# A change to a kernel

A Trainium2 kernel in raw Bass. Each change is traced through the code before it is run; then its result is given, and at the end why.

## The kernel

This version passes the check below. Parts that the changes do not touch are left out, as marked.

~~~python
from contextlib import ExitStack
import concourse.bass as bass
from concourse import mybir
from concourse.alu_op_type import AluOpType as ALU
FP32 = mybir.dt.float32
F32R = mybir.dt.float32r
ACT = mybir.ActivationFunctionType
AX = mybir.AxisListType
P = 128
B, T, C = 16, 112, 256
L, F = 4, 1024
CB = C // P
G = 4
GROUPS = B // G
STEPS = L * GROUPS
# ... lines 16 to 25 left out
S = 375
# ... lines 27 to 46 left out
def logits_out(act, out, g, tiles):
    act.activation(g["logit"][:, :, tiles.start:tiles.stop, :].rearrange("p w k e -> p k w e"),
                   out[:, 0:len(tiles) * 2 * E].rearrange("p (k w e) -> p k w e", w=2, e=E), ACT.Copy)\
# ... lines 50 to 52 left out
def load_half(engine, raw, io, e, h, loaded):
    f = slice(h * FB * P, (h + 1) * FB * P)
# ... lines 55 to 63 left out
def rwkv_phase(nc, g, io):
    ctx = ExitStack()
    with ctx:
        def sb(name, shape, dt=FP32):
            return ctx.enter_context(nc.sbuf_tensor(name, shape, dt))
# ... lines 69 to 73 left out
        stage = g["stage"]
# ... lines 75 to 88 left out
        shift = {k: sb(f"shift{k}", [T, G]) for k in (1, 2)}
        h = {1: sb("h1", [P, CB, G, T1]), 2: sb("h2", [P, CB, G, T1])}
        mixed = {n: sb("mix_" + n, [P, CB, G, T]) for n in ("k", "v", "r", "cr")}
        kp = sb("kp", [P, CB, G, T1])
        v = sb("v", [P, CB, G, T])
        th = sb("th", [P, CB, G, T])
        pp = sb("pp", [P, CB, G, T1])
        reset = sb("reset", [P, G, T1])
        decay = sb("decay", [P, CB, G, T1])
        dp, dk = sb("dp", [P, CB, G, T]), sb("dk", [P, CB, G, T])
        diff = dk
        rw = [sb(f"rw{i}", [P, CB, G, T]) for i in range(2)]
        eu = sb("eu", [P, CB, G, T])
        e1b, e2b = sb("e1b", [P, CB, G, T1]), sb("e2b", [P, CB, G, T1])
        lnden, rec = e2b[:, :, :, 1:T1], e1b[:, :, :, 1:T1]
        aa = sb("aa", [P, CB, G, T1])
        bb = sb("bb", [P, CB, G, T1])
        ckh = sb("ckh", [P, CB, G * T], F32R)
        with nc.sbuf_tensor("mix_ck", [P, CB, G, T], FP32) as t:
            mixed["ck"] = t
        ckl = sb("ckl", [P, CB, G * T], F32R)
        with nc.sbuf_tensor("kf", [P, FT, G * T], FP32) as t:
            kf = [t[:, 2 * j:2 * j + 2] for j in range(FT // 2)]
        t = sb("kfl", [P, FT, G * T], F32R)
        kfl = [t[:, 2 * j:2 * j + 2] for j in range(FT // 2)]
        kfh = sb("kfh", [P, FT, G * T], F32R)
        cth = sb("cth", [T, G, C])
        pair = [ctx.enter_context(nc.psum_tensor(f"pair{i}", [P, 2, 512], FP32)) for i in range(4)]
        params_in = sem("params_in")
        x_in = [sem(f"x_in{c}") for c in range(GROUPS)]
        wexp_done, w_ready = sem("wexp_done"), sem("w_ready")
        w_in = {n: sem("w_in_" + n) for n in ("k", "v", "r", "o", "cr")}
        stage_in, whi_ready, wlo_ready = sem("stage_in"), sem("whi_ready"), sem("wlo_ready")
        const_set = sem("const_set")
        lnstat = {k: sem(f"lnstat{k}") for k in (0, 1, 2)}
        lnlog = {k: sem(f"lnlog{k}") for k in (0, 1, 2)}
        lny0 = {k: sem(f"lny0{k}") for k in (0, 1, 2)}
        xn_ready = {k: sem(f"xn_ready{k}") for k in (1, 2)}
        turned = {k: sem(f"turned{k}") for k in (1, 2)}
        h_ready = {k: sem(f"h_ready{k}") for k in (1, 2)}
        shift_ready = {k: sem(f"shift_ready{k}") for k in (1, 2)}
        mix1_ready, mix2_ready, past_ready = sem("mix1_ready"), sem("mix2_ready"), sem("past_ready")
        ckh_ready, ckl_ready = sem("ckh_ready"), sem("ckl_ready")
        kvr_done, k_out, v_out, th_ready = sem("kvr_done"), sem("k_out"), sem("v_out"), sem("th_ready")
        arg_ready, side_ready, exp_ready = sem("arg_ready"), sem("side_ready"), sem("exp_ready")
        den_ready, num_ready, denlog, rec_ready = sem("den_ready"), sem("num_ready"), sem("denlog"), sem("rec_ready")
        wkv_ready = sem("wkv_ready")
        wo_done = sem("wo_done")
        ck_done, relu_done, square_done = sem("ck_done"), sem("relu_done"), sem("square_done")
        kfh_ready, kfl_ready = sem("kfh_ready"), sem("kfl_ready")
        cr_done, cth_ready = sem("cr_done"), sem("cth_ready")
        cv_done, cq_done, x_done = sem("cv_done"), sem("cq_done"), sem("x_done")
        dve_step = sem("dve_step")
        KVR = (1, 2, 0)
        HIDDEN = (1, 0, 2, 1)
        def valid(m):
            return 0 <= m < STEPS
        block = ctx.enter_context(nc.Block())
        @block.gpsimd
        def _(pool):
            for t in (h[1], h[2], e1b, e2b, aa):
                pool.memset(t[:, :, :, 0:1], 0.0).then_inc(const_set, 1)
            pool.memset(kp[:, :, :, 0:1], NEVER).then_inc(const_set, 1)
            pool.memset(eps[:], EPS).then_inc(const_set, 1)
            pool.memset(most[:], MOST).then_inc(const_set, 1)
            pool.memset(reset[:], 0.0).then_inc(const_set, 1)
            pool.memset(ident[:], 0.0).then_inc(const_set, 1)
            pool.wait_ge(const_set, 10)
# ... lines 157 to 162 stand in the diff
            for c in range(GROUPS):
                sp.dma_start(x[:, c * G:(c + 1) * G, :], xv[:, c * G:(c + 1) * G, :]).then_inc(x_in[c], 16)
                if c == 0:
                    sp.dma_start(ln0w[:], io["ln0_w"].partition_broadcast(T)).then_inc(params_in, 16)
                    sp.dma_start(ln0b[:], io["ln0_b"].partition_broadcast(T)).then_inc(params_in, 16)
                    sp.dma_start(prm[:, :, :, 0:NPRM_IN], io["prm"]).then_inc(params_in, 16)
            uses = (("k", wk, kvr_done, 3), ("v", wv, kvr_done, 3), ("r", wr, kvr_done, 3), ("o", wo, wo_done, 1),
                    ("cr", wcr, cr_done, 1))
            def load_stage(l, name):
                n = 2 * l + (name == "cv")
                if n:
                    sp.wait_ge(whi_ready, n)
                    sp.wait_ge(wlo_ready, n)
                w = io["w_" + name][l].rearrange("p b c -> p (b c)")
                sp.dma_start(stage[:, 0:w.shape[1]], w).then_inc(stage_in, 16)
            for l in range(STEPS // GROUPS):
                if l:
                    load_stage(l, "ck")
                for n, tile, used, per in uses:
                    if l:
                        sp.wait_ge(used, per * GROUPS * l)
                    w = io["w_" + n][l].rearrange("p b c -> p (b c)")
                    sp.dma_start(tile[:].rearrange("p b c -> p (b c)"), w).then_inc(w_in[n], 16)
                    if l == 0 and n == "r":
                        load_stage(l, "ck")
                load_stage(l, "cv")
            sp.dma_start(g["wkv"][:], io["wkv"]).then_inc(g["wkv_in"], 16)
            load_context(sp, io, g["ct"], g["ct_in"], 0)
        @block.vector
        def _(dve):
            steps = [0]
            def did(ins):
                ins.then_inc(dve_step, 1)
                steps[0] += 1
                return steps[0]
            def after(n):
                dve.wait_ge(dve_step, n)
            def chunk(m):
                c = m % GROUPS
                return x[:, c * G:(c + 1) * G, :]
            def param(m, b, name):
                return prm[:, m // GROUPS, b, PRM[name]:PRM[name] + 1]
            def stats(k, xc):
                for i in range(G // 2):
                    dve.bn_stats(st[k][:, i, :], xc[:, 2 * i:2 * i + 2, :].rearrange("p g c -> p c g"))\
                        .then_inc(lnstat[k], 1)
            def rsqrt(k, m):
                dve.wait_ge(lny0[k], m + 1)
                after(did(dve.tensor_tensor(yy[k][:], y0[k][:], y0[k][:], ALU.mult)))
                after(did(dve.scalar_tensor_tensor(yy[k][:], m2[k], C * EPS, yy[k][:], ALU.add, ALU.mult)))
                after(did(dve.scalar_tensor_tensor(rstd[k][:], yy[k][:], -3.0 * C, y0[k][:], ALU.add, ALU.mult)))
            def normalise(k, xc):
                for i in range(G):
                    n = did(dve.tensor_scalar(xc[:, i, :], xc[:, i, :], mean[k][:, i:i + 1], rstd[k][:, i:i + 1],
                                              ALU.subtract, ALU.mult))
                return n
            def set_shift(k):
                dve.scalar_tensor_tensor(shift[k][:], mean[k], -1.0, rstd[k][:], ALU.mult, ALU.mult)\
                    .then_inc(shift_ready[k], 1)
            def first_norm(m):
                xc = chunk(m)
                dve.wait_ge(x_in[m], 16)
                stats(0, xc)
                rsqrt(0, m)
                after(normalise(0, xc))
                dve.wait_ge(params_in, 48)
                n = did(dve.scalar_tensor_tensor(xc, xc, UNIT, ln0w[:].unsqueeze(1).broadcast_to([T, G, C]),
                                                 ALU.mult, ALU.mult))
                after(n)
                after(did(dve.tensor_tensor(xc, xc, ln0b[:].unsqueeze(1).broadcast_to([T, G, C]), ALU.add)))
            def difference(m):
# ... lines 234 to 236 left out
                return did(dve.tensor_tensor(tokens(diff), at(h[1], 1), at(h[1], 0), ALU.subtract))
            def mix1(m):
                after(difference(m))
                for name, mu in zip(("k", "v", "r"), ("tmk", "tmv", "tmr")):
                    for b in range(CB):
                        dve.scalar_tensor_tensor(mixed[name][:, b], diff[:, b], param(m, b, mu),
                                                 h[1][:, b, :, 0:T], ALU.mult, ALU.add).then_inc(mix1_ready, 1)
            def mix2(m, i, name, mu):
                for b in range(CB):
                    dve.wait_ge(past_ready, 2 * CB * m + CB * i + b + 1)
                    dve.scalar_tensor_tensor(mixed[name][:, b], h[2][:, b, :, 1:T1], param(m, b, mu),
                                             mixed[name][:, b], ALU.mult, ALU.add).then_inc(mix2_ready, 1)
            def flat(t):
                return t[:].rearrange("p b g t -> p (b g t)")
            def at(t, first):
                return t[:, :, :, first:first + T].rearrange("p b g t -> p (b g) t")
            def tokens(t):
                return t[:].rearrange("p b g t -> p (b g) t")
            def wkv_arguments(m):
                n = 0
                if m % GROUPS == 0:
                    for b in range(CB):
                        n = did(dve.tensor_scalar(decay[:, b], reset[:], param(m, b, "w"), None, ALU.add))
                    after(n)
                dve.wait_ge(k_out, m + 1)
                n = did(dve.tensor_tensor_scan(flat(pp), flat(decay), flat(kp), 0.0, ALU.add, ALU.max))
                du = rw[m % 2]
                after(n)
                dve.tensor_tensor(tokens(dp), at(pp, 0), at(pp, 1), ALU.subtract).then_inc(arg_ready, 1)
                dve.tensor_tensor(tokens(dk), at(kp, 1), at(pp, 1), ALU.subtract).then_inc(arg_ready, 1)
                for b in range(CB):
                    dve.scalar_tensor_tensor(du[:, b], kp[:, b, :, 1:T1], param(m, b, "u"),
                                             pp[:, b, :, 0:T], ALU.add, ALU.subtract).then_inc(arg_ready, 1)
            def wkv_sums(m):
                dve.wait_ge(exp_ready, 4 * m + 3)
                did(dve.tensor_tensor_scan(flat(bb), flat(e1b), flat(e2b), 0.0, ALU.mult, ALU.add))
                dve.wait_ge(v_out, m + 1)
                n = did(dve.tensor_tensor(at(aa, 1), at(e2b, 1), tokens(v), ALU.mult))
                after(n)
                did(dve.tensor_tensor_scan(flat(aa), flat(e1b), flat(aa), 0.0, ALU.mult, ALU.add))
            def wkv_denominator(m):
                dve.wait_ge(exp_ready, 4 * m + 4)
                dve.tensor_tensor(tokens(dp), tokens(eu), at(bb, 0), ALU.add).then_inc(den_ready, 1)
            def wkv_numerator(m):
                du = rw[m % 2]
                after(did(dve.tensor_tensor(tokens(dk), tokens(eu), tokens(v), ALU.mult)))
                n = did(dve.tensor_tensor(tokens(du), tokens(dk), at(aa, 0), ALU.add))
                dve.wait_ge(th_ready, m + 1)
                after(n)
                dve.scalar_tensor_tensor(du[:], th[:], 1.0, du[:], ALU.add, ALU.mult).then_inc(num_ready, 1)
            def wkv_out(m):
                dve.wait_ge(rec_ready, m + 1)
                dve.wait_ge(mix1_ready, 6 * min(m + 2, STEPS))
                if m:
                    dve.wait_ge(mix2_ready, 4 * m)
                after(did(dve.tensor_tensor(tokens(dk), tokens(dp), at(e1b, 1), ALU.mult)))
                n = did(dve.scalar_tensor_tensor(tokens(dk), tokens(dk), 2.0, at(e1b, 1), ALU.subtract, ALU.mult))
                dve.wait_ge(num_ready, m + 1)
                after(n)
                dve.scalar_tensor_tensor(tokens(rw[m % 2]), tokens(rw[m % 2]), -0.5, tokens(dk), ALU.mult, ALU.mult)\
                    .then_inc(wkv_ready, 1)
            def add_wkv(m):
                xc = chunk(m)
                dve.wait_ge(wo_done, m + 1)
                return did(dve.tensor_tensor(xc.rearrange("p (i g) c -> p i (g c)", i=2),
                                             xc.rearrange("p (i g) c -> p i (g c)", i=2), pair[0][0:T], ALU.add))
            def low_ck(m):
                dve.wait_ge(ckh_ready, m + 1)
                dve.tensor_tensor(ckl[:], mixed["ck"][:].rearrange("p b g t -> p b (g t)"), ckh[:], ALU.subtract)\
                    .then_inc(ckl_ready, 1)
            def low_kf(m, j):
                dve.wait_ge(kfh_ready, FT // 2 * m + j + 1)
                dve.tensor_tensor(kfl[j], kf[j], kfh[:, 2 * j:2 * j + 2], ALU.subtract)\
                    .then_inc(kfl_ready, 1)
            def low_weights(n, tile, high, used, count):
# ... lines 312 to 318 stand in the diff
                    if i == 0:
                        dve.wait_ge(cth_ready, m + 1)
                    dve.wait_ge(cv_done, 2 * m + i + 1)
# ... lines 322 to 334 stand in the diff
            dve.tensor_scalar(prm[:, :, :, pw:pw + 1], prm[:, :, :, pw:pw + 1], -1.0, None, ALU.mult).then_inc(w_ready, 1)
            for name in ("ln1w", "ln2w"):
                p = PRM[name]
                dve.tensor_scalar(prm[:, :, :, p:p + 1], prm[:, :, :, p:p + 1], UNIT, None, ALU.mult).then_inc(w_ready, 1)
            for name, mu in (("pmk", "cmk"), ("pmr", "cmr")):
                p, c = PRM[name], PRM[mu]
                dve.tensor_scalar(prm[:, :, :, p:p + 1], prm[:, :, :, c:c + 1], -1.0, 1.0, ALU.mult, ALU.add)\
                    .then_inc(w_ready, 1)
            dve.wait_ge(w_ready, 5)
            first_norm(0)
            for s in range(-3, STEPS + 1):
                if valid(s):
                    after(add_wkv(s))
                    stats(2, chunk(s))
                if valid(s - 1):
                    low_kf(s - 1, 3)
                if valid(s + 1):
                    wkv_denominator(s + 1)
                if valid(s):
                    rsqrt(2, s)
                    set_shift(2)
                if valid(s + 1):
                    wkv_numerator(s + 1)
                if valid(s + 2):
                    mix1(s + 2)
                if valid(s):
                    mix2(s, 0, "cr", "cmr")
                if valid(s - 1):
# ... lines 363 to 388 stand in the diff
                    wkv_sums(s + 2)
                if valid(s):
                    if s % GROUPS == 0:
# ... lines 392 to 397 stand in the diff
        def _(act):
            def param(m, b, name):
                return prm[:, m // GROUPS, b, PRM[name]:PRM[name] + 1]
            def padded(t):
                return t.rearrange("p (g t) -> p g t", t=T)
            def rsqrt0(k, m):
                act.wait_ge(lnstat[k], G // 2 * (m + 1))
                act.activation(lnv[k][:], m2[k], ACT.Ln, bias=eps[0:T, :], scale=1.0 / C).then_inc(lnlog[k], 1)
                act.wait_ge(lnlog[k], m + 1)
                act.activation(y0[k][:], lnv[k][:], ACT.Exp, scale=-0.5).then_inc(lny0[k], 1)
            def norm_out(k, m, banks, w, b_):
                for b in range(CB):
                    act.wait_ge(turned[k], CB * m + b + 1)
                    act.activation(h[k][:, b, :, 1:T1], padded(banks[:, b, 0:G * T]), ACT.Identity,
                                   bias=param(m, b, b_), scale=param(m, b, w)).then_inc(h_ready[k], 1)
            def past(m, i, name, mu):
                act.wait_ge(h_ready[2], CB * (m + 1))
                if m:
                    act.wait_ge(*((cr_done, m) if name == "cr" else (ck_done, 4 * m)))
                for b in range(CB):
                    act.activation(mixed[name][:, b], h[2][:, b, :, 0:T], ACT.Copy, scale=param(m, b, mu))\
                        .then_inc(past_ready, 1)
            def normalise(k, m):
                act.wait_ge(shift_ready[k], m + 1)
                xc = x[:, (m % GROUPS) * G:(m % GROUPS + 1) * G, :]
                for i in range(G):
                    ins = act.activation(xn[k][:, i, :], xc[:, i, :], ACT.Identity, bias=shift[k][:, i:i + 1],
                                         scale=rstd[k][:, i:i + 1])
                ins.then_inc(xn_ready[k], 1)
            def out(m, which, dst, done, func=ACT.Copy, scale=1.0):
                act.wait_ge(kvr_done, 3 * m + which + 1)
                act.activation(dst, pair[KVR[which]][:, :, 0:G * T].rearrange("p b (g t) -> p b g t", t=T), func,
                               scale=scale).then_inc(done, 1)
            def high_ck(m):
                act.wait_ge(mix2_ready, 4 * m + 4)
                act.activation(ckh[:], mixed["ck"][:].rearrange("p b g t -> p b (g t)"), ACT.Copy).then_inc(ckh_ready, 1)
            def hidden(m, j):
                act.wait_ge(ck_done, 4 * m + j + 1)
                if m and j == 0:
                    act.wait_ge(cv_done, 2 * m)
                t = kf[j]
                act.activation(t, pair[HIDDEN[j]][:, :, 0:G * T], ACT.Relu).then_inc(relu_done, 1)
                act.wait_ge(relu_done, 4 * m + j + 1)
                act.activation(t, t, ACT.Square).then_inc(square_done, 1)
                act.wait_ge(square_done, 4 * m + j + 1)
                act.activation(kfh[:, 2 * j:2 * j + 2], t, ACT.Copy).then_inc(kfh_ready, 1)
            def high_weights(n, tile, used, count):
# ... lines 445 to 451 stand in the diff
                    for b in range(CB):
                        act.activation(e1b[:, b, :, 1:T1], dp[:, b], ACT.Exp, bias=param(m, b, "w"))\
                            .then_inc(exp_ready, 1)
                elif what == 1:
                    act.activation(e2b[:, :, :, 1:T1], dk[:], ACT.Exp).then_inc(exp_ready, 1)
                else:
                    act.activation(eu[:], rw[m % 2][:], ACT.Relu, bias=most[:], scale=-1.0).then_inc(side_ready, 1)
                    act.wait_ge(side_ready, m + 1)
                    act.activation(eu[:], eu[:], ACT.Exp, bias=most[:], scale=-1.0).then_inc(exp_ready, 1)
            def reciprocal0(m):
                act.wait_ge(den_ready, m + 1)
                act.activation(lnden, dp[:], ACT.Ln).then_inc(denlog, 1)
                act.wait_ge(denlog, m + 1)
                act.activation(rec, lnden, ACT.Exp, scale=-1.0).then_inc(rec_ready, 1)
# ... lines 466 to 472 stand in the diff
            act.wait_ge(params_in, 48)
            act.preload_act_table_set(LN_EXP)
            act.activation(prm[:, :, :, PRM["w"]:PRM["w"] + 1], prm[:, :, :, PRM["td"]:PRM["td"] + 1],
                           ACT.Exp).then_inc(wexp_done, 1)
            act.wait_ge(w_ready, 5)
            rsqrt0(0, 0)
            for s in range(-3, STEPS + 1):
                if valid(s + 1):
                    wkv_exp(s + 1, 2)
                if valid(s + 2):
                    normalise(1, s + 2)
                if valid(s):
                    rsqrt0(2, s)
                if valid(s + 1):
                    reciprocal0(s + 1)
                if valid(s + 2):
                    norm_out(1, s + 2, pair[2], "ln1w", "ln1b")
                if valid(s):
                    normalise(2, s)
                    norm_out(2, s, pair[0], "ln2w", "ln2b")
                    past(s, 0, "cr", "pmr")
                if s < 0:
                    rsqrt0(1, s + 3)
                if valid(s + 2):
                    out(s + 2, 0, kp[:, :, :, 1:T1], k_out)
                if valid(s):
                    past(s, 1, "ck", "pmk")
                    if s % GROUPS == 0:
                        l = s // GROUPS
                        high_weights(2 * l, wckh, ck_done, 4 * GROUPS * l)
                    high_ck(s)
                if valid(s + 2):
                    if s + 2:
                        act.wait_ge(num_ready, s + 2)
                    out(s + 2, 1, v[:], v_out)
                if valid(s + 2) or valid(s):
                    act.preload_act_table_set(EXP_TANH)
                if valid(s + 2):
                    out(s + 2, 2, th[:], th_ready, ACT.Tanh, 0.5)
                if valid(s):
                    gate(s)
                    if s % GROUPS == 0:
                        l = s // GROUPS
# ... lines 516 to 523 stand in the diff
                    hidden(s, 1)
# ... lines 525 to 530 stand in the diff
                    hidden(s, 2)
                    hidden(s, 3)
        @block.tensor
        def _(pe):
            pe.wait_ge(const_set, 12)
            def turn(k, m, banks):
                pe.wait_ge(xn_ready[k], m + 1)
                for b in range(CB):
                    for i in range(G):
                        ins = pe.transpose(banks[:, b, i * T:(i + 1) * T], xn[k][:, i, b * P:(b + 1) * P],
                                           ident[0:T, 0:T])
                    ins.then_inc(turned[k], 1)
            def project(m, which, w, src, name):
                pe.wait_ge(w_in[name], 16 * (m // GROUPS + 1))
                for o in range(CB):
                    for b in range(CB):
                        if o == 0:
                            pe.wait_ge(mix1_ready, 6 * m + CB * which + b + 1)
                        ins = pe.matmul(pair[KVR[which]][:, o, 0:G * T], w[:, b, o * P:(o + 1) * P],
                                        src[:, b].rearrange("p g t -> p (g t)"), start=b == 0, stop=b == CB - 1)
                ins.then_inc(kvr_done, 1)
            def tokens_out(banks, src, w, ready, count, waits):
                for i in range(G):
                    for b in range(CB):
                        if i == 0 and b < waits:
                            pe.wait_ge(ready, count + b + 1)
                        ins = pe.matmul(banks[0:T, i // 2, (i % 2) * C:(i % 2 + 1) * C], src[:, b, i, :], w[:, b, :],
                                        start=b == 0, stop=b == CB - 1)
                return ins
            def hidden(m, j):
                banks = pair[HIDDEN[j]]
                for i in range(2):
                    n = 0
                    o = (2 * j + i) * P
                    for w, a in ((wckh, ckh), (wckl, ckh), (wckh, ckl)):
                        if i == 0 and j == 0 and a is ckl:
                            pe.wait_ge(ckl_ready, m + 1)
                        for b in range(CB):
                            ins = pe.matmul(banks[:, i, 0:G * T], w[:, b * F + o:b * F + o + P], a[:, b, :],
                                            start=n == 0, stop=n == 3 * CB - 1)
                            n += 1
                ins.then_inc(ck_done, 1)
            def channel_out(m, pairs):
                for p in pairs:
                    pe.wait_ge(kfl_ready, FT // 2 * m + p + 1)
                    for i in range(G):
                        for f in range(2):
                            j = 2 * p + f
                            for n, (a, w) in enumerate(((kfh[:, j], wcvh), (kfh[:, j], wcvl), (kfl[p][:, f], wcvh))):
                                ins = pe.matmul(pair[3][0:T, i // 2, (i % 2) * C:(i % 2 + 1) * C],
                                                a[:, i * T:(i + 1) * T], w[:, j * C:(j + 1) * C],
                                                start=j == n == i % 2 == 0,
                                                stop=j == FT - 1 and n == 2 and i % 2 == 1)
                        if i % 2 and p == FT // 2 - 1:
                            ins.then_inc(cv_done, 1)
            for s in range(-3, STEPS + 1):
                m = s
                if valid(m):
                    pe.wait_ge(w_in["o"], 16 * (m // GROUPS + 1))
                    if m:
                        pe.wait_ge(relu_done, 4 * m - 2)
                    else:
                        pe.wait_ge(th_ready, 2)
                    tokens_out(pair[0], rw[m % 2], wo, wkv_ready, m, 1).then_inc(wo_done, 1)
                m = s - 1
                if valid(m):
                    pe.wait_ge(wlo_ready, 2 * (m // GROUPS) + 2)
                    pe.wait_ge(cth_ready, m + 1)
# ... lines 599 to 622 left out
                if valid(m):
                    pe.wait_ge(w_in["cr"], 16 * (m // GROUPS + 1))
                    if m:
                        pe.wait_ge(cq_done, 2 * m)
                    tokens_out(pair[3], mixed["cr"], wcr, mix2_ready, 4 * m, CB).then_inc(cr_done, 1)
                    pe.wait_ge(wlo_ready, 2 * (m // GROUPS) + 1)
# ... lines 629 to 640 left out
def attention_phase(nc, g, io):
    ctx = ExitStack()
    with ctx:
        def sb(name, shape, dt=FP32):
            return ctx.enter_context(nc.sbuf_tensor(name, shape, dt))
# ... lines 646 to 654 left out
        cth, ctl = ([sb(f"{n}{i}", [P, CB, S + 1], F32R) for i in range(2)] for n in ("ach", "acl"))
# ... lines 656 to 703 left out
        def stage(n):
# ... lines 705 to 752 left out
        def _(dve):
# ... lines 754 to 760 left out
            def chunk(c):
                return x[:, c * G:(c + 1) * G, :]
# ... lines 763 to 768 left out
            def spread(t):
                return t[:].unsqueeze(2).broadcast_to([t.shape[0], t.shape[1], D])
            def split_rows(j, n):
                r = slice(j, j + n)
                after(did(dve.tensor_copy(rowh[:, r], rows[:, r])))
                n1 = did(dve.tensor_tensor(rowl[:, r], rows[:, r], rowh[:, r], ALU.subtract))
                n2 = did(dve.tensor_scalar(rowm[:, r], rowh[:, r], ident[:, 0:1], None, ALU.mult))
                after(max(n1, n2))
                dve.scalar_tensor_tensor(bias[:, r], rowl[:, r], ident[:, 1:2], rowm[:, r], ALU.mult, ALU.add)\
                    .then_inc(bias_ready, 1)
            def output_bias():
                dve.wait_ge(pbias_done, 1)
                after(did(dve.tensor_tensor(rows[0:2, 2, :], kvp[0:2, 0:C], rows[0:2, 2, :], ALU.add)))
# ... lines 782 to 793 left out
            def low_context(s):
# ... lines 795 to 798 left out
                dve.tensor_tensor(ctl[s % 2][:, :, 0:S], ct[s // CG % 2][:, :, c0:c0 + S], cth[s % 2][:, :, 0:S],
                                  ALU.subtract).then_inc(ctl_ready, 1)
            def k_arguments(s):
# ... lines 802 to 808 left out
                dve.tensor_tensor(heads(ks), ps, spread(top), ALU.subtract).then_inc(arg_ready, 1)
            def k_normalise(s):
                ks = k[s % 2][:]
                dve.wait_ge(exp_ready, s + 1)
                after(did(dve.tensor_reduce(total[:], heads(ks), AX.X, ALU.add)))
                after(did(dve.reciprocal(rec[:], total[:])))
                dve.tensor_tensor(heads(ks), heads(ks), spread(rec), ALU.mult).then_inc(k_ready, 1)
            def stats(i, c):
                xc = chunk(c)
                for j in range(G // 2):
                    dve.bn_stats(st[i][:, j, :], xc[:, 2 * j:2 * j + 2, :].rearrange("p g c -> p c g"))\
                        .then_inc(lnstat[i], 1)
            def rsqrt(i, c):
                dve.wait_ge(lny0[i], c + 1)
                after(did(dve.tensor_tensor(yy[i][:], y0[i][:], y0[i][:], ALU.mult)))
                after(did(dve.scalar_tensor_tensor(yy[i][:], m2[i], C * EPS, yy[i][:], ALU.add, ALU.mult)))
                after(did(dve.tensor_scalar(yy[i][:], yy[i][:], UNIT, 1.5, ALU.mult, ALU.add)))
                after(did(dve.tensor_tensor(rstd[i][:], yy[i][:], y0[i][:], ALU.mult)))
                dve.scalar_tensor_tensor(shift[i][:], mean[i], -1.0, rstd[i][:], ALU.mult, ALU.mult)\
                    .then_inc(shift_ready[i], 1)
            def add_input(c):
                dve.wait_ge(xin_in[c % 2], 16 * (c // 2 + 1))
                dve.tensor_tensor(chunk(c), chunk(c), xin[c % 2][:], ALU.add).then_inc(sum_done, 1)
                dve.wait_ge(sum_done, c + 1)
                stats(1, c)
            def q_arguments(c):
# ... lines 835 to 839 left out
                dve.tensor_tensor(heads(qc), head_banks(qbanks), spread(qtop), ALU.subtract).then_inc(qarg_ready, 1)
            def q_normalise(c):
                qc = q[c % 2][:]
                dve.wait_ge(qexp_ready, c + 1)
                after(did(dve.tensor_reduce(qtotal[:], heads(qc), AX.X, ALU.add)))
# ... lines 845 to 849 left out
            def attend(c):
# ... lines 851 to 854 left out
                dve.tensor_tensor(qc, qc, num[:], ALU.add).then_inc(o_ready, 1)
            def add_attention(c):
                dve.wait_ge(pj_done, c + 1)
                dve.tensor_tensor(chunk(c), chunk(c), tiles(abanks), ALU.add).then_inc(x2_added, 1)
                dve.wait_ge(x2_added, c + 1)
                stats(2, c)
            def split_x2(c):
                cols = slice(c * G * T, (c + 1) * G * T)
                dve.wait_ge(g["x2t_ready"], c + 1)
                after(did(dve.tensor_copy(g["xh"][:, :, cols], g["x2t"][:, :, cols])))
                dve.tensor_tensor(g["xl"][:, :, cols], g["x2t"][:, :, cols], g["xh"][:, :, cols], ALU.subtract)\
                    .then_inc(g["xl_ready"], 1)
            def low_weights(j):
                dve.wait_ge(g["wh_ready"], j + 1)
                dve.tensor_tensor(part(g["wl"][0], j), part(g["raw"][0], j), part(g["wh"][0], j), ALU.subtract)\
                    .then_inc(g["wl_ready"], 1)
            dve.wait_ge(wkvh_ready, 1)
            dve.tensor_tensor(wkvl[:], wkv, wkvh[:], ALU.subtract).then_inc(wkvl_ready, 1)
# ... lines 873 to 879 left out
            for n in range(SLOTS):
                i, c1, c2 = stage(n)
# ... lines 882 to 897 left out
                if i == 0 and c1 is not None:
                    rsqrt(1, c1)
# ... lines 900 to 905 left out
                if i == 3 and c2 is not None:
                    rsqrt(2, c2)
# ... lines 908 to 911 left out
        def _(act):
            def v_out(s):
                if s >= 2:
                    act.wait_ge(kv_done, s - 1)
                for tiles, first, done, ready in ((slice(0, 2), STILES + 1, v01_done, v01_ready),
                                                  (slice(2, 3), STILES, v2_done, v2_ready)):
                    act.wait_ge(done, s + 1)
                    act.activation(v[s % 2][:, tiles, :, 0:P], proj[0:ST, first:first + tiles.stop - tiles.start, :]
                                   .rearrange("p t (b c) -> p t b c", b=CB), ACT.Copy).then_inc(ready, 1)
            def rsqrt0(i, c):
                act.wait_ge(lnstat[i], G // 2 * (c + 1))
                act.activation(lnv[i][:], m2[i], ACT.Ln, bias=eps[0:T, :], scale=1.0 / C).then_inc(lnlog[i], 1)
                act.wait_ge(lnlog[i], c + 1)
                act.activation(y0[i][:], lnv[i][:], ACT.Exp, scale=-0.5).then_inc(lny0[i], 1)
            def normalise(i, c, done):
                act.wait_ge(shift_ready[i], c + 1)
                for j in range(c * G, (c + 1) * G):
                    ins = act.activation(x[:, j, :], x[:, j, :], ACT.Identity, bias=shift[i][:, j % G:j % G + 1],
                                         scale=rstd[i][:, j % G:j % G + 1])
                ins.then_inc(done, 1)
            def x2_out(c):
                act.wait_ge(g["x2_turned"], CB * (c + 1))
                act.activation(g["x2t"][:, :, c * G * T:(c + 1) * G * T], qbanks[:, :, 0:G * T], ACT.Copy)\
                    .then_inc(g["x2t_ready"], 1)
            def high_weights(j):
                if j == 0:
                    act.wait_ge(g["raw_in"][0], 48)
                act.activation(part(g["wh"][0], j), part(g["raw"][0], j), ACT.Copy).then_inc(g["wh_ready"], 1)
            def high_context(s):
# ... lines 941 to 946 left out
                act.activation(cth[s % 2][:, :, 0:S], ct[s // CG % 2][:, :, c0:c0 + S], ACT.Copy).then_inc(cth_ready, 1)
            act.preload_act_table_set(LN_EXP)
            act.wait_ge(wkv_in, 16)
            act.activation(wkvh[:], wkv, ACT.Copy).then_inc(wkvh_ready, 1)
# ... lines 951 to 954 left out
            for n in range(SLOTS):
                i, c1, c2 = stage(n)
# ... lines 957 to 961 left out
                if i == 0 and c1 is not None:
                    rsqrt0(1, c1)
                if i == 3 and c2 is not None:
                    rsqrt0(2, c2)
                if i == 3 and c1 is not None:
                    act.wait_ge(q_turned, CB * (c1 + 1))
                    act.activation(qt[c1 % 2][:], qbanks[:, :, 0:G * T], ACT.Copy).then_inc(qt_ready, 1)
# ... lines 969 to 973 left out
                if i == 1 and c2 is not None:
                    act.wait_ge(o_turned, CB * (c2 + 1))
                    act.activation(ot[:], abanks[:, :, 0:G * T], ACT.Copy).then_inc(ot_ready, 1)
                if i == 0 and c1 is not None:
                    normalise(1, c1, x1_ready)
                    act.wait_ge(x1_turned, CB * (c1 + 1))
                    act.activation(xt[:], qbanks[:, :, 0:G * T], ACT.Copy).then_inc(xt_ready, 1)
# ... lines 981 to 988 left out
        def _(pe):
            def add_bias(out, j, tokens):
                return pe.matmul(out, onesr[:, 0:tokens], bias[:, j, :], start=False, stop=True)
            def project(s):
                def tile(out, t, cols):
                    n = 0
                    for a, w in ((cth, wkvh), (cth, wkvl), (ctl, wkvh)):
# ... lines 996 to 1005 left out
                for t in range(2):
                    ins = tile(STILES + 1 + t, t, slice(C, 2 * C))
# ... lines 1008 to 1011 left out
                tile(STILES, 2, slice(C, 2 * C))
                if s == 0:
                    pe.wait_ge(bias_ready, 1)
                tile(2, 2, slice(0, C)).then_inc(v2_done, 1)
                for t in range(2):
                    ins = tile(t, t, slice(0, C))
# ... lines 1018 to 1047 left out
            for n in range(SLOTS):
                i, c1, c2 = stage(n)
# ... lines 1050 to 1101 left out
def expert_phase(nc, g, io):
    ctx = ExitStack()
    with ctx:
        def sb(name, shape, dt=FP32):
            return ctx.enter_context(nc.sbuf_tensor(name, shape, dt))
# ... lines 1107 to 1142 left out
        def columns(c):
            return slice(c * COLS, min((c + 1) * COLS, N))
# ... lines 1145 to 1165 left out
        def _(sp):
# ... lines 1167 to 1174 left out
            for c in range(GROUPS):
                k = slice(tiles(c).start, tiles(c).stop)
# ... lines 1177 to 1181 left out
        def _(dve):
# ... lines 1183 to 1189 left out
            def split_x(c):
                cols = slice(c * G * T, (c + 1) * G * T)
                dve.wait_ge(xt_ready, c + 1)
                after(did(dve.tensor_copy(xh[:, :, cols], xt[:, :, cols])))
                dve.tensor_tensor(xl[:, :, cols], xt[:, :, cols], xh[:, :, cols], ALU.subtract).then_inc(xl_ready, 1)
            def low_weights(e, h, j):
                reached(dve, wh_ready, e * SPLIT_E + 3 * h + j + 1)
                reached(dve, down_done, e * DOWN_E + downs(h * GROUPS - GROUPS))
                dve.tensor_tensor(part(wl[h], j), part(raw[h], j), part(wh[h], j), ALU.subtract).then_inc(wl_ready, 1)
            def combine_weights():
# ... lines 1200 to 1204 left out
                dve.tensor_tensor(lf, lf, top[:].unsqueeze(2).broadcast_to([P, 2 * TILES, E]), ALU.subtract)\
                    .then_inc(larg_ready, 1)
                dve.wait_ge(lexp_ready, 1)
                after(did(dve.tensor_reduce(total[:], lf, AX.X, ALU.add)))
# ... lines 1209 to 1211 left out
                after(did(dve.tensor_reduce(cws[:], ct, AX.X, ALU.add)))
                after(did(dve.tensor_scalar(cws[:], cws[:], 1e-9, None, ALU.add)))
# ... lines 1214 to 1225 left out
            def low_h(e, n):
# ... lines 1227 to 1229 left out
                dve.tensor_tensor(hl[t % 2][:, f, 0:w], hf[f % 2][:, 0:w], hh[t % 2][:, f, 0:w], ALU.subtract)\
                    .then_inc(hl_ready, 1)
            def accumulate(e, t, start):
                for i, k in enumerate(tiles(t % GROUPS)):
# ... lines 1234 to 1240 left out
                    else:
                        if i == 0:
                            dve.wait_ge(acc_done, e * ACC_E + accs(t - GROUPS + 1))
                        ins = dve.scalar_tensor_tensor(a, ps, w, a, ALU.mult, ALU.add)
# ... lines 1245 to 1259 left out
            def final_stats(c):
                k = tiles(c)
                xc = xk[:, k.start:k.stop, :]
                dve.wait_ge(xk_in, 16)
                dve.wait_ge(acc_done, (E - 1) * ACC_E + accs(STEPS_E - GROUPS + c) + len(k))
                after(did(dve.tensor_tensor(xc, xc, acc[:, k.start:k.stop, :], ALU.add)))
# ... lines 1266 to 1273 left out
            def final_scale(c):
                k = slice(tiles(c).start, tiles(c).stop)
                dve.wait_ge(lny0, c + 1)
                after(did(dve.tensor_tensor(yy[:, k], y0[:, k], y0[:, k], ALU.mult)))
                after(did(dve.scalar_tensor_tensor(yy[:, k], mv[:, k, 1], EPS, yy[:, k], ALU.add, ALU.mult)))
                after(did(dve.tensor_scalar(yy[:, k], yy[:, k], -0.5, 1.5, ALU.mult, ALU.add)))
# ... lines 1280 to 1296 left out
        def _(act):
            def high_weights(e, h, j):
# ... lines 1299 to 1301 left out
                act.activation(part(wh[h], j), part(raw[h], j), ACT.Copy).then_inc(wh_ready, 1)
            def high_h(e, n):
# ... lines 1304 to 1308 left out
                act.activation(hh[t % 2][:, f, 0:w], hf[f % 2][:, 0:w], ACT.Copy).then_inc(hh_ready, 1)
# ... lines 1310 to 1324 left out
            act.activation(xt[:, :, (GROUPS - 1) * G * T:N], turned[:, :, 0:G * T], ACT.Copy).then_inc(xt_ready, 1)
# ... lines 1326 to 1334 left out
            def rsqrt0(c):
                k = slice(tiles(c).start, tiles(c).stop)
                act.wait_ge(lnstat, c + 1)
                act.activation(lnv[:, k], mv[:, k, 1], ACT.Ln, bias=eps[:]).then_inc(lnlog, 1)
                act.wait_ge(lnlog, c + 1)
                act.activation(y0[:, k], lnv[:, k], ACT.Exp, scale=-0.5).then_inc(lny0, 1)
            def final_norm(c):
                act.wait_ge(shift_ready, c + 1)
                for k in tiles(c):
                    ins = act.activation(acc[:, k, :], xk[:, k, :], ACT.Identity, bias=shift[:, k:k + 1],
                                         scale=rstd[:, k:k + 1])
                ins.then_inc(out_ready, 1)
            rsqrt0(0)
            rsqrt0(1)
            for c in range(GROUPS):
                final_norm(c)
                if c + 2 < GROUPS:
                    rsqrt0(c + 2)
# ... lines 1353 to 1402 left out
def build(nc, io):
    with ExitStack() as ctx:
# ... lines 1405 to 1415 left out
        g["stage"] = g["raw"][0][:, 0:CB * F]
# ... lines 1417 to 1428 left out
def lay_out(inputs):
    import numpy as np
    def rows(w):
        *lead, k, n = w.shape
# ... lines 1433 to 1450 left out
def kernel(**inputs):
# ... lines 1452 to 1455 left out
    io = {n: nc.dram_tensor(f"in_{n}", a.shape, mybir.dt.from_np(a.dtype), kind="ExternalInput").ap()
# ... lines 1457 to 1462 left out
~~~

## The check

Each version is built for the chip and then run in the instruction-level simulator with its race detector on. The run must end, and the outputs must be finite and agree with the reference within bounds. A version can fail by a data race, a semaphore race, a deadlock, NaN or inf, wrong values, a read of memory that it has not written, or a refusal by the build. The simulator fills memory that was never written with NaN and refuses most reads of bytes that still belong to an earlier tile. The race detector takes semaphore waits and drains, with what follows from them, as order. Queue order serves between TensorE's matmuls and transposes, except in the row-tile case below; on another engine it does not order a compute instruction's write after an earlier compute instruction's read, whatever the distance. It also counts as data races, when nothing orders them, two engines on one PSUM bank and 32-partition quadrant, reads included; two matmuls from different row tiles of one tiling mode into one bank and quadrant; and two Pool instructions in which different Q7 cores both read or both write the same 16 partitions, the cores being counted from each operand's start partition. A wait on an engine's compute instruction covers its earlier compute instructions. Most reads of SBUF or PSUM bytes last written under another tensor's name are refused, padding included.

## Change 1, to the kernel above

~~~diff
--- before.py
+++ after.py
@@ -157,6 +157,11 @@
             pool.memset(reset[:, :, 0:1], 2 * NEVER).then_inc(const_set, 1)
             pool.affine_select(out=ident[:], in_=ident[:], compare_op=ALU.not_equal, fill=1.0, base=0,
                                pattern=[[-1, P]], channel_multiplier=1).then_inc(const_set, 1)
+            for m in range(STEPS):
+                c = m % GROUPS
+                pool.wait_ge(cq_done, 2 * (m + 1))
+                pool.dma_start(x[:, c * G:(c + 1) * G, :], cth[:], accum_op=ALU.add).then_inc(x_done, 16)
+            pool.wait_ge(x_done, 16 * STEPS)
         @block.sync
         def _(sp):
             xv = io["x"].rearrange("b t c -> t b c")
@@ -312,7 +317,8 @@
                 dve.wait_ge(whi_ready, n + 1)
                 if count:
                     dve.wait_ge(used, count)
-                dve.tensor_tensor(tile[:], stage[:, 0:tile.shape[1]], high[:], ALU.subtract).then_inc(wlo_ready, 1)
+                dve.scalar_tensor_tensor(tile[:], stage[:, 0:tile.shape[1]], 0.5 if n % 2 else 1.0, high[:], ALU.mult,
+                                         ALU.subtract).then_inc(wlo_ready, 1)
             def gate_channel(m):
                 for i in range(2):
                     g2 = slice(2 * i, 2 * i + 2)
@@ -322,13 +328,6 @@
                     dve.scalar_tensor_tensor(cth[:, g2], cth[:, g2], 1.0,
                                              pair[3][0:T, i].rearrange("p (g c) -> p g c", c=C),
                                              ALU.add, ALU.mult).then_inc(cq_done, 1)
-            def add_channel(m):
-                xc = chunk(m)
-                for i in range(2):
-                    g2 = slice(2 * i, 2 * i + 2)
-                    dve.wait_ge(cq_done, 2 * m + i + 1)
-                    dve.scalar_tensor_tensor(xc[:, g2], cth[:, g2], 0.5, xc[:, g2], ALU.mult, ALU.add)\
-                        .then_inc(x_done, 1)
             dve.wait_ge(const_set, 12)
             dve.wait_ge(wexp_done, 1)
             pw = PRM["w"]
@@ -363,26 +362,23 @@
                     gate_channel(s - 1)
                 if valid(s):
                     mix2(s, 1, "ck", "cmk")
-                if valid(s - 1):
-                    add_channel(s - 1)
                 if valid(s):
                     low_ck(s)
                     if s % GROUPS == 0:
                         l = s // GROUPS
                         low_weights(2 * l, wckl, wckh, ck_done, 4 * GROUPS * l)
-                if valid(s + 3):
-                    if s + 3 >= GROUPS:
-                        dve.wait_ge(x_done, 2 * (s + 3 - GROUPS + 1))
+                if s < 0:
                     stats(1, chunk(s + 3))
                 if valid(s + 1):
                     wkv_out(s + 1)
                 if valid(s + 2):
                     wkv_arguments(s + 2)
+                if s >= 0 and valid(s + 3):
+                    if s + 3 >= GROUPS:
+                        dve.wait_ge(x_done, 16 * (s + 3 - GROUPS + 1))
+                    stats(1, chunk(s + 3))
                 if valid(s):
                     low_kf(s, 0)
-                if valid(s + 3):
-                    rsqrt(1, s + 3)
-                    set_shift(1)
                 if valid(s):
                     low_kf(s, 1)
                 if valid(s + 2):
@@ -392,6 +388,9 @@
                         l = s // GROUPS
                         low_weights(2 * l + 1, wcvl, wcvh, cv_done, 2 * GROUPS * l)
                     low_kf(s, 2)
+                if valid(s + 3):
+                    rsqrt(1, s + 3)
+                    set_shift(1)
                 if s + 4 < GROUPS:
                     first_norm(s + 4)
         @block.scalar
@@ -445,7 +444,8 @@
                 act.wait_ge(stage_in, 16 * (n + 1))
                 if count:
                     act.wait_ge(used, count)
-                act.activation(tile[:], stage[:, 0:tile.shape[1]], ACT.Copy).then_inc(whi_ready, 1)
+                act.activation(tile[:], stage[:, 0:tile.shape[1]], ACT.Copy, scale=0.5 if n % 2 else 1.0)\
+                    .then_inc(whi_ready, 1)
             def wkv_exp(m, what):
                 act.wait_ge(arg_ready, 4 * m + (what + 1 if what < 2 else 4))
                 if what == 0:
@@ -466,7 +466,7 @@
             def gate(m):
                 act.wait_ge(cr_done, m + 1)
                 if m:
-                    act.wait_ge(x_done, 2 * m)
+                    act.wait_ge(x_done, 16 * m)
                 act.activation(cth[:], pair[3][0:T].rearrange("p i (g c) -> p (i g) c", c=C), ACT.Tanh,
                                scale=0.5).then_inc(cth_ready, 1)
             act.wait_ge(const_set, 12)
@@ -516,8 +516,6 @@
                         high_weights(2 * l + 1, wcvh, cv_done, 2 * GROUPS * l)
                 if valid(s + 2) or valid(s):
                     act.preload_act_table_set(LN_EXP)
-                if s >= 0 and valid(s + 3):
-                    rsqrt0(1, s + 3)
                 if valid(s):
                     hidden(s, 0)
                 if valid(s):
@@ -525,6 +523,8 @@
                 if valid(s + 2):
                     wkv_exp(s + 2, 0)
                     wkv_exp(s + 2, 1)
+                if s >= 0 and valid(s + 3):
+                    rsqrt0(1, s + 3)
                 if s + 4 < GROUPS:
                     rsqrt0(0, s + 4)
                 if valid(s):
~~~

### Trace

1. Hunks in order.
 - Pool: 16 accumulating DMAs `x chunk += cth`, each behind `cq_done >= 2(m+1)`, adding 16 to `x_done`, then a wait for 256.
 - `low_weights`: `tensor_tensor` becomes `scalar_tensor_tensor` with factor 0.5 for odd n.
 - DVE: `add_channel` and its calls are removed. `stats(1)` for s>=0 moves behind `wkv_arguments`, waiting for `x_done` in units of 16. `rsqrt(1)` and `set_shift(1)` move behind `low_kf(s, 2)`.
 - ACT: `high_weights` gets the factor, `gate` waits for 16*m, and `rsqrt0(1)` for s>=0 moves behind `wkv_exp(s + 2, 1)`.

2. Is the DMA legal? The Trainium skill's DMA page gives accumulation to SWDGE, so the GpSimd queue is the right issuer. The destination `x[:, c*G:(c+1)*G, :]` and the source `cth` are both [112, 4, 256]. Each partition moves 1024 elements (4096 B if `x` is FP32; its declaration is left out). No destination element is named twice, and dim 0 alone steps partitions. Legal on the printed facts.

3. Who wrote cth before the DMA reads it? ACT `gate(m)` writes the whole tile, then DVE `gate_channel(m)` rewrites it in two halves, each adding 1 to `cq_done`. For m=0 Pool waits for 2, for m=7 it waits for 16, and for m=15 it waits for 32. All totals are met exactly by the halves up to m, so the whole source has landed.

4. Can the DMA's read and write of x chunk m race with another access? DVE `add_wkv(m)` wrote it, with an `after` following, and `stats(2, m)` precedes `gate_channel(m)` on DVE, so the `cq_done` wait covers both. ACT `normalise(2, m)` also reads it. `gate(m)` follows on ACT, and `gate_channel(m)` waits for `cth_ready` m+1. That chain reaches Pool. The accumulate has no rival on the same bytes, which is what the skill's accumulation warning demands.

5. Who reads the chunk afterwards? At iteration s DVE does `stats(1, chunk(s + 3))`, the chunk of step s-1, behind `x_done >= 16*(s+3-4+1) = 16s`.
 - s=1: 16, DMA 0 done, chunk 0.
 - s=6: 96, DMA 5, chunk 1.
 - s=12: 192, DMA 11, chunk 3.
 - s=0: no wait; chunk 3 comes from `first_norm(3)`, run at s=-1, whose last write is followed by `after`.
 ACT `normalise(1, s+3)` waits for `shift_ready`, which follows on DVE. The last four chunks are covered by Pool's wait for 256 before its stream of the block ends.

6. Could two DMAs in flight fill `x_done` together? DMA m+1 needs `gate_channel(m+1)`, which needs `gate(m+1)`, which waits for `x_done >= 16(m+1)`. That value requires DMA m to be complete. At most one is in flight, so 16s has one possible meaning at each wait. The same wait protects `cth` from being overwritten by ACT while the DMA reads it. The semaphore question closes.

7. Does anything wait in a circle? At s=1 DVE issues `gate_channel(0)` before `mix2(s, 1)` and well before its wait for 16. DMA 0 needs only that. ACT `gate(1)` waits for 16 too, and DVE does not need ACT past `gate(1)` until `low_kf(1, 0)`, which stands behind `gate_channel(0)`. In the middle, ACT runs `hidden(s, 0)`, `hidden(s, 1)`, `wkv_exp(s+2, 0/1)`, then `rsqrt0(1, s+3)`. DVE gives `arg_ready` and then `lnstat[1]` before `low_kf(s, 0)`. DVE reaches `rsqrt(1, s+3)` only after `low_kf(s, 2)`, which needs `hidden(s, 2)`, and that lies after `rsqrt0` on ACT, whose `lnstat` was already given.

8. For s<0, `rsqrt0(1, s+3)` stays early on ACT and `stats(1)` stays ahead of `wkv_arguments`. At s=-2 ACT needs `lnstat[1]` = 4 before `out(0, 0)`; DVE gives it before waiting for `k_out` = 1. Then `wkv_sums(0)` waits for `exp_ready` 3 and `v_out` 1, both ahead of `rsqrt0(0, 2)` on ACT. `rsqrt(1, 1)` and `first_norm(2)` follow on DVE. No cycle there. At s=16 only `gate_channel(15)` is left, and Pool's final DMA ends the chain.

9. Did the removed `add_channel` carry a needed self-wait? It waited for `cq_done` on DVE. The next DVE write is `low_ck`, which waits for `ckh_ready` s+1. ACT gives that after `mix2_ready` 4s+4, so it covers every DVE instruction up to `mix2(s, 1)`. Later writes in `wkv_out` inherit that cover. At s=16 nothing follows that needed it.

10. Moving `rsqrt(1)` removes some `after` waits before `wkv_sums`. Its writes to `bb` follow the `wkv_denominator` read, covered by `wkv_numerator`'s `after`. `aa` was read by the numerator's second op, also waited for. `wkv_out`'s last op reads `dk`, and the scan's `after(n)` inside `wkv_arguments` covers it before `dk` is rewritten. `low_kf` and `low_weights` keep their own waits, so no cover is missing.

11. Statistics buffers of k=1: `stats(1, s+3)` rewrites `st[1]` after the previous `set_shift(1)`. Between them stand `add_wkv`'s `after` or `first_norm`'s, and `mix1`'s. `rstd[1]` and `shift[1]` are rewritten after `lny0[1]` s+4, and ACT issued `normalise(1, s+2)` before that `rsqrt0`, so its reads are covered. ACT's `lnv[1]` and `y0[1]` are rewritten after `lnstat[1]`, which DVE gives after consuming the old `y0[1]`.

12. Does ACT `hidden` lose an order by running before `rsqrt0`? `hidden(s, 0)` waits for `cv_done` 2s, whose matmuls waited for all four `kfl_ready` of step s-1. That frees `kf`/`kfl` and `kfh`. `wkv_exp` is guarded by `arg_ready`, which follows `wkv_out`'s reads of `e1b`. Both Ln and Exp of the moved `rsqrt0` still run under the preloaded LN_EXP set.

13. Values: channel value weights have n=2l+1, odd, on both engines. High is the rounded 0.5*raw, low is 0.5*raw - high. The sum is half the old product, and `(tanh+1)*cv` then equals the old `0.5*cth` addend. The wck pair has n=2l and factor 1.0. Operands start at partition 0 in SBUF, so the DVE form is unobjectionable. Expert weights use other functions.

14. PSUM: `pair[3]` is still released by `cq_done`. `pair[2]` is reused by `turn(1)` behind `xn_ready[1]`, and ACT's `normalise(1)` follows `hidden(s-1, 2)` in its queue. The left-out PE lines are not judged.

15. The riskiest new access is the accumulating write to x beside later statistics and gates. It is closed by `dve.wait_ge(x_done, 16 * (s + 3 - GROUPS + 1))` and by `act.wait_ge(x_done, 16 * m)`, which also keeps one DMA in flight. No fault was found, and a pass is expected.

Verdict before the run: it passes the check (chance of passing: 86 in 100).

### Result

The version passed the check. It also gave the right result on a Trainium2 chip.

## Why change 1 passed

A near version deadlocked:

~~~text
DeadlockException: Deadlock detected!
simulate(): machine quiescent with 29 timeline(s) still parked — deadlock:
  core 0 I-116: parked on SemWait { wait: SyncWait { sync_type: semaphore, id: 127, ant_name: Some("whi_ready"), wait_mode: sem_ge_imm, wait_value: Some(1), wait_reg: None }, receive_overhead_ns: 0 }
  core 0 I-1707: parked on SemWait { wait: SyncWait { sync_type: semaphore, id: 131, ant_name: Some("lnstat1"), wait_mode: sem_ge_imm, wait_value: Some(4), wait_reg: None }, receive_overhead_ns: 8 }
[cut]
~~~

From that version to this one:

~~~diff
--- before.py
+++ after.py
@@ -368,9 +368,11 @@
                         l = s // GROUPS
                         low_weights(2 * l, wckl, wckh, ck_done, 4 * GROUPS * l)
+                if s < 0:
+                    stats(1, chunk(s + 3))
                 if valid(s + 1):
                     wkv_out(s + 1)
                 if valid(s + 2):
                     wkv_arguments(s + 2)
-                if valid(s + 3):
+                if s >= 0 and valid(s + 3):
                     if s + 3 >= GROUPS:
                         dve.wait_ge(x_done, 16 * (s + 3 - GROUPS + 1))
~~~

The weak point is start-up. At s=-2, ACT runs `rsqrt0(1, s + 3)`, which waits for `lnstat[1]` ≥ 2·(1+1) = 4, before `out(0, 0)`, the first instruction to raise `k_out`. On DVE, `wkv_arguments(0)` waits for `k_out` ≥ 1. The four increments must therefore be issued ahead of that wait. `if s < 0:` with `stats(1, chunk(s + 3))` in front of `wkv_out` and `wkv_arguments` does this: two come at s=-3 and two at s=-2.

The near version had only `if valid(s + 3):` behind `wkv_arguments`. DVE then stood at `k_out` ≥ 1 with `lnstat[1]` at 2, and ACT stood at 4. The message shows that wait: `lnstat1`, `wait_value: Some(4)`. The other printed line, `whi_ready` ≥ 1, is likely SP in `load_stage(0, "cv")`, held up because ACT never reached its first `high_weights`. DVE's own wait is in the cut part.

For s ≥ 0 the later place is safe, because ACT's `rsqrt0(1, s + 3)` follows `out` and both `wkv_exp` calls. The deciding rule comes from the code: each engine passes its waits in program order. The added DMA is ordered by `cq_done` before it and `x_done` after it. The simulator run and a separate chip run both gave a good result.

The trace in hindsight. The forecast was right. Step 8 decided it: it found the s=-2 pair, `lnstat[1]` = 4 against `k_out` = 1, which is exactly the near version's cycle. Step 8 has one false phrase, "At s=16 only `gate_channel(15)` is left": DVE also runs `low_kf(15, 3)` there, under `valid(s - 1)`. The step's conclusion does not depend on the phrase, since `low_kf(15, 3)` stands ahead of `gate_channel(15)` on DVE. Steps 3 to 6 recount correctly: 2, 16 and 32 for `cq_done`; 16, 96 and 192 for `x_done`. Step 14 leans on PE lines that are partly left out, and step 2 on an element size for `x` that is not printed; the passing runs settle both doubts.

To carry over. When work is moved past a wait on one engine's queue, run the prologue trips by hand on both queues and check that each wait's increments are issued before the issuing engine itself waits for something that stands behind that wait on the other queue. Steady-state trips may be ordered differently, as `s < 0` is here.
